# A change to a kernel

A Trainium2 kernel in raw Bass. Each change is traced through the code before it is run; then its result is given, and at the end why.

## The inputs

From the reference program:

~~~python
kernel_name = 'mk_adaln_ffn_d2_seqx_r8_7d9d22'
~~~

The reference program's inputs, by name, type and shape:

~~~text
x: float32 [64, 32, 512]
itok_B_0_7: int32 [64]
itok_B_2182_4065: int32 [64]
itok_B_6_15: int32 [64]
_lenS: int32 [64]
L0_cond_W_sess: float32 [8, 32, 64]
L0_cond_b_sess: float32 [8, 64]
L0_cond_W2: float32 [64, 32]
L0_cond_b2: float32 [32]
L0_ffn_qweight: int32 [64, 512]
L0_ffn_qzeros: int32 [4, 64]
L0_ffn_scales: float16 [4, 512]
L0_ffn_bias: float16 [512]
L1_cond_base_weight: float32 [512, 512]
L1_cond_base_bias: float32 [512]
L1_cond_lora_A_w: float32 [32, 16, 512]
L1_cond_lora_B_w: float32 [32, 512, 16]
L1_ffn_W: float32 [512, 512]
L1_ffn_b: float32 [512]
L1_ffn_A: float32 [512, 32]
L1_ffn_Bmat: float32 [32, 512]
L1_ffn_LiMEs: float32 [8, 32]
~~~

## The kernel

This version passes the check below. Parts that the changes do not touch are left out, as marked.

~~~python
from contextlib import ExitStack
import concourse.bass as bass
from concourse import mybir
F32 = mybir.dt.float32
F32R = mybir.dt.float32r
F16 = mybir.dt.float16
I32 = mybir.dt.int32
ALU = mybir.AluOpType
ACT = mybir.ActivationFunctionType
AX = mybir.AxisListType
P = 128
def adaln_ffn_program(nc, x, sess_ids, seq_lens, lora_ids, chan_counts, W_sess, b_sess, W2, b2,
                      qweight, qzeros, scales, bias16_in, Wb, bb, lora_A, lora_B, W, b, A, Bmat, LiMEs, out):
    NB, C, D = x.shape
    NT = NB * C // P
    BT = P // C
    NS, _, HID = W_sess.shape
    NA, RK, _ = lora_A.shape
    KC = D // P
    R32, NE = A.shape[1], LiMEs.shape[0]
    RH = BT * RK
    NZ = 2 * NE + R32
    ZW = 64
    NX = 2 * KC + 1
    NP = 3 * KC
    EPS, WEPS = 1e-6, 1e-9
    NI = 5
    NW = 4
    x_rows = x.rearrange("b c t -> (b c) t")
    out_rows = out.rearrange("b c t -> (b c) t")
    L_dram = nc.dram_tensor("L_dram", [NA * RK, 2 * D], F32).ap()
    L_z_dram = nc.dram_tensor("L_z_dram", [NA * RK, 2 * ZW], F32).ap()
    with ExitStack() as ctx:
        def sb(name, shape, dt):
            return ctx.enter_context(nc.sbuf_tensor(name, shape, dt))
        def sem(name):
            return ctx.enter_context(nc.semaphore(name))
        x_all = sb("x_all", [P, NT, D], F32)
        xT_all = sb("xT_all", [P, NT, NX, P], F32R)
        AT = sb("AT", [P, NA, KC, 2, RK], F32R)
        G = sb("G", [P, 2, KC, D], F32R)
        WT = sb("WT", [P, 2, KC, D], F32R)
        Wbs = sb("Wbs", [P, 2, KC, D], F32R)
        az = sb("az", [P, 2, 2 * BT, KC, 2, RK], F32R)
        gel = sb("gel", [P, 2, D], F32)
        wide = sb("wide", [P, D], F32)
        W16 = sb("W16", [P, KC, D], F16)
        c16 = sb("c16", [P, D], F16)
        cT16 = sb("cT16", [P, D], F16)
        f16 = sb("f16", [P, D], F16)
        iota16 = sb("iota16", [P, D], F16)
        bias16 = sb("bias16", [P, D], F16)
        wsel = sb("wsel", [P, NW, HID], F32)
        wbd = sb("wbd", [P, 2, 2, HID], F32)
        lz = sb("lz", [P, 2, 2 * ZW], F32R)
        hm2 = sb("hm2", [P, 2, RH], F32)
        zsum = sb("zsum", [P, P], F32)
        mask16 = sb("mask16", [P, D], F16)
# ... lines 59 to 65 left out
        m32 = sb("m32", [P, BT], F32)
        m16 = sb("m16", [P, 2, BT], F32)
        m4 = sb("m4", [P, 4, BT], F32)
        m2 = sb("m2", [P, 2], F32)
        hmask = sb("hmask", [P, BT, RK], F32)
        sel = sb("sel", [P, 5, NT], F32)
        idx_w = sb("idx_w", [P, NT], I32)
        idx_l = sb("idx_l", [P, NT], I32)
        pid_i = sb("pid_i", [P, 4], I32)
        pid_f = sb("pid_f", [P, 4], F32)
        q_shift = sb("q_shift", [P, 1], I32)
        mch = sb("mch", [P, NT, 2], F32)
        bsess = sb("bsess", [P, NT * 2], F32)
        W2bd = sb("W2bd", [P, 2, C], F32)
        b2col = sb("b2col", [P, 1], F32)
        liT = sb("liT", [R32, NE], F32)
        onehot = sb("onehot", [NS, NB], F32)
# ... lines 83 to 94 left out
        def xT_part(tile, n):
            return xT_flat[:, tile * NX * P:tile * NX * P + n]
# ... lines 97 to 114 left out
        b_raw = W16_raw[0:NS, 2 * KC * R32:2 * KC * R32 + HID]
# ... lines 116 to 123 left out
        BD = gel[:, 0, :]
        zw = gel[:, 1, :].rearrange("p (t r) -> p t r", t=NT)
        rt = W16_raw.rearrange("p (i n) -> p i n", n=NT * NE)
        ps = [ctx.enter_context(nc.psum_tensor(f"ps{i}", [P, D], F32)) for i in range(3)]
        ps_ct = ctx.enter_context(nc.psum_tensor("ps_ct", [P, 2 * D], F16))
        ps += [ps_ct[:, :].bitcast(F32)]
        ps += [ctx.enter_context(nc.psum_tensor(f"ps{i}", [P, D], F32)) for i in range(4, 8)]
        ps_hid, ps_c, ps_f, ps_x, ps_z = ps[0:2], ps[2], ps[4], ps[5], ps[6]
        W_bank = ps[0:4]
        ids_f = ps[4][:, 0:4 * NB].rearrange("p (i n) -> p i n", i=4)
        G_bank = ps[4:8]
# ... lines 135 to 139 left out
        dma = {n: sem("dma_" + n) for n in names_dma}
        s_L_st = [sem("L_stored0"), sem("L_stored1")]
        s_Lz_st = sem("L_z_stored")
        s_const, s_masks, s_row, s_idp, s_ids, s_deq, s_qz, s_z16 = (sem(n) for n in (
            "const_ready", "masks_ready", "ids_row", "ids_psum", "ids_ready", "dequant_done", "zero_nibbles", "zeros_f16"))
# ... lines 145 to 150 left out
        s_bsp, s_bs, s_fAp, s_fA, s_D2p, s_Rz = (sem(n) for n in (
            "bsess_psum", "bsess_ready", "fA_psum", "fAT_ready", "D2_psum", "Rz_ready"))
# ... lines 153 to 157 left out
        s_lzd = [sem("lz_in0"), sem("lz_in1")]
        s_Lr = [sem(f"L_rows_in{u}") for u in range(NW)]
        s_az = [sem("az_in0"), sem("az_in1")]
        s_gate, s_wbd = sem("gather_gate"), sem("wbd_ready")
        s_hid, s_gelu, s_cond, s_mask, s_c16, s_ctp, s_cT, s_ffn, s_f16, s_b16, s_x1, s_xTp, s_hi, s_lo = (
            sem(n) for n in ("hid_psum", "gelu_done", "cond_psum", "tmask", "c16_ready", "ct_psum", "cT_ready",
                             "ffn_psum", "f16_ready", "f16_biased", "x1_ready", "x1T_psum", "x1T_hi", "x1T_lo"))
# ... lines 165 to 171 left out
        R_MAX, R_SCALE, R_LOGITS, R_DIFF, R_W, R_WT = 1, 2, 3, 4, 5, 6
        FINISH = [7, 8, 9, 10, 11, 12, 0, 1, 2, 3, 4, 13, 5, 6, 14, 15]
# ... lines 174 to 177 left out
        def row(v):
            return v.rearrange("(a n) -> a n", a=1)
        def in_group(t):
            return "x0" if t < 2 else "x1" if t < 4 else f"x{t // 4 + 1}"
        @block.sync
        def _(sp):
            def load_x(name, a, b):
                sp.dma_start(x_all[:, a:b, :], x_rows[a * P:b * P, :].rearrange("(a p) t -> p a t", p=P)).then_inc(dma[name], 16)
# ... lines 186 to 191 left out
            def load_lB(m):
                sp.dma_start(lB_raw[m].rearrange("p a j r -> p a (j r)"),
                             lora_B[m * (NA // KC):(m + 1) * (NA // KC)].rearrange("a (p j) r -> p a (j r)", j=KC)).then_inc(dma[f"lB{m}"], 16)
# ... lines 195 to 212 left out
            def store_L(m):
                sp.wait_ge(s_Llo, m + 1)
                sp.dma_start(L_dram[m * P:(m + 1) * P, :].rearrange("p (s n) -> p s n", s=2),
                             L_st[m // 2][:, m % 2, :, :].bitcast(F32)).then_inc(s_L_st[m % 2], 16)
# ... lines 217 to 220 left out
            def fetch_az(t):
                if t >= 2:
                    sp.wait_ge(s_hz, t - 1)
                for j in range(BT):
                    a = sp.value_load(ids_i[0:1, 2, BT * t + j:BT * t + j + 1], min_val=0, max_val=NA - 1)
                    sp.dma_start(az[:, t % 2, j:j + 1].rearrange("p j k s r -> p j (k s r)").bitcast(F32),
                                 AT[:, bass.ds(a, 1)].rearrange("p a k s r -> p a (k s r)").bitcast(F32)).then_inc(s_az[t % 2], 16)
# ... lines 228 to 249 left out
        def _(pool):
            count = [0]
            def link(ins):
                count[0] += 1
                ins.then_inc(s_pool, 1)
                pool.wait_ge(s_pool, count[0])
            def band(ap, pattern, width, mult=1, base=0):
                link(nc.gpsimd.affine_select(out=ap, in_=ap, compare_op=ALU.is_ge, fill=0.0, base=base,
                                             pattern=pattern, channel_multiplier=mult))
                link(nc.gpsimd.affine_select(out=ap, in_=ap, compare_op=ALU.is_ge, fill=0.0, base=width - 1 - base,
                                             pattern=[[-s, c] for s, c in pattern], channel_multiplier=-mult))
            nc.gpsimd.memset(ones2[:, :], 1.0).then_inc(s_const, 1)
            link(nc.gpsimd.memset(ident[:, :], 0.0))
            nc.gpsimd.affine_select(out=ident[:, :], in_=ident[:, :], compare_op=ALU.not_equal, fill=1.0, base=0,
# ... lines 264 to 267 left out
            band(m32[:, :], [[-C, BT]], C)
            band(m16[:, :, :], [[-P // 2, 2], [-RK, BT]], RK)
            pool.sem_inc(s_masks, 1)
            link(nc.gpsimd.memset(W2bd[:, :, :], 0.0))
            pool.sem_inc(s_masks, 1)
            nc.gpsimd.iota(iota16[:, :], pattern=[[1, D]], base=0, channel_multiplier=0,
                           allow_small_or_imprecise_dtypes=True)
            nc.gpsimd.memset(hmask[:, :, :], 1.0)
            link(nc.gpsimd.memset(rowsel[:, :], 1.0))
            def gather_w(t):
                u = t % NW
                if t >= NW:
                    pool.wait_ge(s_wbd, t - NW + 1)
                pool.sem_inc(s_gate, 1)
                nc.gpsimd.indirect_dma_start(
                    wsel[:, u, :], None, W_sess.rearrange("s c h -> (s c) h"),
                    bass.IndirectOffsetOnAxis(idx_w[:, t:t + 1], 0)).then_inc(s_wg[u], 16)
            def make_wbd(t):
                pool.wait_ge(s_wg[t % NW], 16 * (t // NW + 1))
                if t >= 2:
                    pool.wait_ge(s_hid, t - 1)
                nc.gpsimd.tensor_tensor(
                    wbd[:, t % 2, :, :], wsel[:, t % NW, :].unsqueeze(1).to_broadcast([P, 2, HID]),
                    mch[:, t, :].unsqueeze(2).to_broadcast([P, 2, HID]), ALU.mult).then_inc(s_wbd, 1)
            def gather_lz(t):
                if t >= 2:
                    pool.wait_ge(s_l48, t - 1)
                pool.sem_inc(s_gate, 1)
                nc.gpsimd.indirect_dma_start(
                    lz[:, t % 2, :].bitcast(F32), None, L_z_dram,
                    bass.IndirectOffsetOnAxis(idx_l[:, t:t + 1], 0)).then_inc(s_lzd[t % 2], 16)
            def gather_L(t):
                u = t % NW
                if t >= NW:
                    pool.wait_ge(s_main, t - NW + 1)
                pool.sem_inc(s_gate, 1)
                nc.gpsimd.indirect_dma_start(
                    L_rows[:, u, :, :].rearrange("p h d -> p (h d)").bitcast(F32), None, L_dram,
                    bass.IndirectOffsetOnAxis(idx_l[:, t:t + 1], 0)).then_inc(s_Lr[u], 16)
            pool.wait_ge(s_ids, 1)
            for t in range(NW):
                gather_w(t)
# ... lines 310 to 333 left out
            pool.sem_inc(s_masks, 1)
            nc.gpsimd.memset(zp[:, :, 3, 2:R32], 0.0).then_inc(s_zones, 1)
            nc.gpsimd.memset(zp[:, :, 3, 0:2], 1.0).then_inc(s_zones, 1)
            for t in range(NI, NT):
                gather_L(t)
        @block.scalar
        def _(act):
            def copy(dst, src):
                return nc.scalar.activation(dst, src, ACT.Copy)
            for i, ids in ((2, lora_ids), (1, seq_lens)):
                act.dma_start(ids_i[0:1, i, :], row(ids)).then_inc(dma["ids"], 16)
            act.dma_start(fA[:, :, :], A.rearrange("(p j) r -> p j r", j=KC)).then_inc(dma["fA"], 16)
            act.dma_start(li_raw[:, :], LiMEs).then_inc(dma["li"], 16)
            act.dma_start(b_raw[:, :], b_sess).then_inc(dma["bsess_in"], 16)
            act.wait_ge(s_masks, 2)
            for h in range(2):
                act.dma_start(W2bd[HID * h:HID * h + HID, h, :], W2).then_inc(dma["w2"], 16)
            act.dma_start(b2col[:, :],
                          b2.rearrange("(n a) -> n a", a=1).unsqueeze(0).to_broadcast([BT, C, 1])).then_inc(dma["w2"], 16)
            act.wait_ge(s_const, 2)
            nc.scalar.activation(small[0:2, 8:9], ident[0:2, 0:1], ACT.Gelu)
            def WT_hi(j):
                act.wait_ge(s_Wtr, j + 1)
                copy(WT[:, 0, j, :], W_bank[j][:, :]).then_inc(s_WThi, 1)
            def Wb_hi(j):
                act.wait_ge(dma[f"Wb{j}"], 16)
                copy(Wbs[:, 0, j, :], Wb_raw[:, j, :]).then_inc(s_Wbhi, 1)
# ... lines 361 to 370 left out
            def lB_hi(m):
                act.wait_ge(dma[f"lB{m}"], 16)
                copy(lBs[:, 0, :, m * P:(m + 1) * P].rearrange("p j (a r) -> p j a r", r=RK),
                     lB_raw[m].rearrange("p a j r -> p j a r")).then_inc(s_lBhi, 1)
            def L_hi(m):
                act.wait_ge(s_Lp, m + 1)
                copy(L_st[m // 2][:, m % 2, 0, :], L_bank[m][:, :]).then_inc(s_Lhi, 1)
            def A_hi(k):
                act.wait_ge(s_Ap, k + 1)
                copy(AT[:, :, k, 0, :], A_bank[k][:, :].rearrange("p (a r) -> p a r", r=RK)).then_inc(s_Ahi, 1)
            def gelu(t):
                act.wait_ge(s_hid, t + 1)
                if t == 0:
                    act.wait_ge(s_bs, 1)
                    act.wait_ge(s_idp, 1)
                else:
                    act.wait_ge(s_cond, t)
                for p in range(2):
                    nc.scalar.activation(gel[:, p, :], ps_hid[p][:, :], ACT.Gelu,
                                         bias=bsess[:, 2 * t + p:2 * t + p + 1]).then_inc(s_gelu, 1)
            def f_copy(t):
                act.wait_ge(s_ffn, t + 1)
                if t == 0:
                    act.wait_ge(s_deq, 1)
                else:
                    act.wait_ge(s_x1, t)
                copy(f16[:, :], ps_f[:, :]).then_inc(s_f16, 1)
            def z_lo(t):
                act.wait_ge(s_hz, t + 1)
                if t > 0:
                    act.wait_ge(s_hTp, t)
                copy(zlo, ps_z[:, P:2 * P]).then_inc(s_zlo, 1)
            def hT_hi(t):
                act.wait_ge(s_hTp, t + 1)
                copy(xT_all[:, t, NX - 1, :], ps_z[:, 2 * P:3 * P]).then_inc(s_hThi, 1)
            def x_hi(t):
                act.wait_ge(s_xTp, t + 1)
                if t == 4:
                    act.wait_ge(s_Lp, KC)
                    act.wait_ge(s_Lzp, 1)
                if t == 8:
                    for m in range(2):
                        act.wait_ge(s_L_st[m], 16 * KC // 2)
                    act.wait_ge(s_Lz_st, 16)
                    act.wait_ge(s_bst, 1)
                    act.wait_ge(s_crowp, 1)
                copy(xT_all[:, t, 0:KC, :].rearrange("p k c -> p (k c)"), ps_x[:, :]).then_inc(s_hi, 1)
            def G_z_hi():
                act.wait_ge(s_Gzp, 1)
                for par in range(2):
                    copy(az[:, par, BT:2 * BT].rearrange("p j k s r -> p k j s r")[:, :, :, 0, :],
                         ps[3][:, 0:KC * ZW].rearrange("p (k j r) -> p k j r", k=KC, r=RK)).then_inc(s_Gzhi, 1)
# ... lines 423 to 469 left out
        def _(dve):
            count = [0]
            def link(ins):
                count[0] += 1
                ins.then_inc(s_chain, 1)
                dve.wait_ge(s_chain, count[0])
            def tt(o, a, bb_, op):
                return nc.vector.tensor_tensor(o, a, bb_, op)
            def ts_(o, a, s1, s2, op0, op1=None):
                return nc.vector.tensor_scalar(o, a, s1, s2, op0, op1) if op1 is not None else \
                    nc.vector.tensor_scalar(o, a, s1, None, op0)
            def stt(o, a, s, c, op0, op1):
                return nc.vector.scalar_tensor_tensor(out=o, in0=a, scalar=s, in1=c, op0=op0, op1=op1)
            def lo_of(dst, src, hi):
                return tt(dst, src, hi.bitcast(F32), ALU.subtract)
            dve.wait_ge(dma["ids"], 64)
            nc.vector.tensor_copy(ids_row, ids_i[0:1, :, :].rearrange("p i n -> p (i n)")).then_inc(s_row, 1)
            dve.wait_ge(s_masks, 1)
            nc.vector.tensor_copy(ident16[:, :], ident[:, :]).then_inc(s_const, 1)
            link(ts_(pid_i[:, 1:2], pid_i[:, 0:1], C - 1, None, ALU.bitwise_and))
            link(ts_(pid_i[:, 2:3], pid_i[:, 0:1], RK - 1, None, ALU.bitwise_and))
            link(ts_(pid_i[:, 3:4], pid_i[:, 0:1], 1, None, ALU.bitwise_and))
            link(nc.vector.tensor_copy(pid_f[:, :], pid_i[:, :]))
            link(ts_(q_shift[:, 0:1], pid_i[:, 3:4], 4, None, ALU.logical_shift_left))
            link(nc.vector.tensor_copy(oddp[:, :], pid_f[:, 3:4]))
            link(tt(m2[:, :], m32[:, 0:2], m32[:, 2:4], ALU.add))
            link(nc.vector.tensor_copy(m4[:, :, :], m32[:, :].unsqueeze(1).to_broadcast([P, 4, BT])))
            link(tt(m4[:, 2, :], m16[:, 0, :], m16[:, 1, :], ALU.add))
            dve.wait_ge(s_idp, 1)
# ... lines 499 to 502 left out
            link(nc.vector.tensor_copy(idx_w[:, :], sel[:, 4, :]))
            link(ts_(sel[:, 4, :], sel[:, 2, :], float(RK), pid_f[:, 2:3], ALU.mult, ALU.add))
            link(nc.vector.tensor_copy(idx_l[:, :], sel[:, 4, :]))
            link(ts_(sel[:, 4, :], sel[:, 3, :], pid_f[:, 1:2], None, ALU.is_gt))
            tt(mch[:, :, :], sel[:, 4, :].unsqueeze(2).to_broadcast([P, NT, 2]),
               m2[:, :].unsqueeze(1).to_broadcast([P, NT, 2]), ALU.mult).then_inc(s_ids, 1)
            ts_(onehot[:, :], ids_f[0:NS, 0, :], pid_f[0:NS, 0:1], None, ALU.is_equal).then_inc(s_ids, 1)
            def WT_lo(j):
                dve.wait_ge(s_WThi, j + 1)
                lo_of(WT[:, 1, j, :], W_bank[j][:, :], WT[:, 0, j, :]).then_inc(s_WTlo, 1)
            def Wb_lo(j):
                dve.wait_ge(s_Wbhi, j + 1)
                lo_of(Wbs[:, 1, j, :], Wb_raw[:, j, :], Wbs[:, 0, j, :]).then_inc(s_Wblo, 1)
# ... lines 516 to 539 left out
            link(nc.vector.tensor_copy(Rz[:, 0, :, NE:2 * NE], d2))
            lo_of(Rz[:, 1, :, NE:2 * NE], d2, Rz[:, 0, :, NE:2 * NE]).then_inc(s_Rz, 1)
            dve.wait_ge(s_bsp, 1)
            nc.vector.tensor_copy(bsess[:, :], ps[1][:, 0:2 * NT]).then_inc(s_bs, 1)
            dve.wait_ge(dma["q"], 16)
            link(ts_(q_i, q_i, q_shift[:, 0:1], None, ALU.logical_shift_right))
            dve.wait_ge(s_z16, 1)
            dve.wait_ge(dma["sc"], 16)
            def unpack(c):
                link(ts_(q_nib[c % 2], q_i, 4 * c, 15, ALU.logical_shift_right, ALU.bitwise_and))
                link(tt(f16[:, :], q_nib[c % 2], zero16[:, :], ALU.subtract))
                return tt(W16[:, c, :], f16[:, :], scale16[:, :], ALU.mult)
            def lB_lo(m):
                rows = slice(m * P, (m + 1) * P)
                dve.wait_ge(s_lBhi, m + 1)
                lo_of(lBs[:, 1, :, rows].rearrange("p j (a r) -> p j a r", r=RK), lB_raw[m].rearrange("p a j r -> p j a r"),
                      lBs[:, 0, :, rows].rearrange("p j (a r) -> p j a r", r=RK)).then_inc(s_lBlo, 1)
            link(unpack(0))
            lB_lo(0)
# ... lines 559 to 566 left out
            def L_lo(m):
                dve.wait_ge(s_Lhi, m + 1)
                lo_of(L_st[m // 2][:, m % 2, 1, :], L_bank[m][:, :], L_st[m // 2][:, m % 2, 0, :]).then_inc(s_Llo, 1)
            def A_lo(k):
                dve.wait_ge(s_Ahi, k + 1)
                lo_of(AT[:, :, k, 1, :], A_bank[k][:, :].rearrange("p (a r) -> p a r", r=RK), AT[:, :, k, 0, :]).then_inc(s_Alo, 1)
            def G_z():
                dve.wait_ge(s_Gzhi, 2)
                gz = ps[3][:, 0:KC * ZW].rearrange("p (k j r) -> p k j r", k=KC, r=RK)
                for par in range(2):
                    dst = az[:, par, BT:2 * BT].rearrange("p j k s r -> p k j s r")
                    lo_of(dst[:, :, :, 1, :], gz, dst[:, :, :, 0, :]).then_inc(s_Gz, 1)
            def bb_and_Bmat():
                dve.wait_ge(dma["bb"], 16)
                bbw = bb_raw[:, :].unsqueeze(2).to_broadcast([P, KC, P])
                link(nc.vector.tensor_copy(bbB[:, 0, :, :], bbw))
                tt(bbB[:, 1, :, :], bbw, bbB[:, 0, :, :].bitcast(F32), ALU.subtract).then_inc(s_bbB, 1)
                dve.wait_ge(dma["Bm"], 16)
                link(ts_(bm_raw[:, :], bm_raw[:, :], 0.5, None, ALU.mult))
                link(nc.vector.tensor_copy(Bstk[:, :], bm_raw[:, :]))
                lo_of(Bstk[P // 2:P, :], bm_raw[P // 2:P, :], Bstk[P // 2:P, :]).then_inc(s_Bm_split, 1)
            def L_z():
                dve.wait_ge(s_Lzp, 1)
                lzp = ps[7][:, 0:KC * ZW].rearrange("p (m w) -> p m w", w=ZW)
                link(nc.vector.tensor_copy(Lz_st[:, :, 0, :], lzp))
                lo_of(Lz_st[:, :, 1, :], lzp, Lz_st[:, :, 0, :]).then_inc(s_Lz, 1)
            def constant_z():
                dve.wait_ge(s_czp, 1)
                dve.wait_ge(dma["bz_in"], 16)
                link(nc.vector.tensor_copy(cz[:, :], ps_z[:, 0:NZ]))
                tt(cz[:, 0:NE], cz[:, 0:NE], bz[:, :], ALU.add).then_inc(s_cz, 1)
            def constant_row():
                dve.wait_ge(s_crowp, 1)
                dve.wait_ge(dma["crow_in"], 16)
                tt(crow, crow, ps[7][:, :], ALU.add).then_inc(s_crow, 1)
            def constant_rows_of_Bstk(step):
                last = slice(3 * R32, P)
                if step == 0:
                    dve.wait_ge(s_crow, 1)
                    dve.wait_ge(s_masks, 4)
                    link(nc.vector.tensor_copy(f32r_row[last, :], crow[last, :]))
                if step == 1:
                    link(lo_of(crow[last, :], crow[last, :], f32r_row[last, :]))
                if step == 2:
                    link(ts_(crow[last, :], crow[last, :], rowsel[last, 1:2], None, ALU.mult))
                if step == 3:
                    stt(Bstk[last, :], f32r_row[last, :].bitcast(F32), rowsel[last, 0:1], crow[last, :],
                        ALU.mult, ALU.add).then_inc(s_bst, 1)
            def sum_hz(t):
                dve.wait_ge(s_zlo, t + 1)
                tt(zsum[:, :], ps_z[:, 0:P], zlo, ALU.add).then_inc(s_zsum, 1)
            def mask_h(t):
                dve.wait_ge(s_zsum, t + 1)
                if t > 0:
                    dve.wait_ge(s_hTp, t)
                tt(hm2[:, :, :], zsum[:, 0:RH].unsqueeze(1).to_broadcast([P, 2, RH]),
                   hmask[:, :, :].rearrange("p j r -> p (j r)").unsqueeze(1).to_broadcast([P, 2, RH]), ALU.mult).then_inc(s_hm, 1)
            def f_bias(t):
                dve.wait_ge(s_f16, t + 1)
                if t == 0:
                    dve.wait_ge(dma["bias"], 16)
                tt(f16[:, :], f16[:, :], bias16[:, :], ALU.add).then_inc(s_b16, 1)
            def make_x1(t):
                dve.wait_ge(s_b16, t + 1)
                tt(x_all[:, t, :], x_all[:, t, :], f16[:, :], ALU.add).then_inc(s_x1, 1)
            def time_mask(t):
                if t > 0:
                    dve.wait_ge(s_c16, t)
                ts_(mask16[:, :], iota16[:, :], sel[:, 1, t:t + 1], None, ALU.is_lt).then_inc(s_mask, 1)
            def make_c(t):
                dve.wait_ge(s_cond, t + 1)
                dve.wait_ge(s_mask, t + 1)
                if t == 0:
                    dve.wait_ge(dma["w2"], 16 * 3)
                else:
                    dve.wait_ge(s_ctp, t)
                stt(c16[:, :], ps_c[:, :], b2col[:, :], mask16[:, :], ALU.add, ALU.mult).then_inc(s_c16, 1)
            def hT_lo(t):
                dve.wait_ge(s_hThi, t + 1)
                lo = slice(P // 2, P)
                lo_of(xT_all[lo, t, NX - 1, :], ps_z[lo, 2 * P:3 * P], xT_all[lo, t, NX - 1, :]).then_inc(s_hTlo, 1)
            def add_z(t):
                dve.wait_ge(s_l48, t + 1)
                tt(zall[:, t, :], zsum[:, ZW:ZW + NZ], ps_z[:, 3 * P:3 * P + NZ], ALU.add).then_inc(s_zc, 1)
            def cT_copy(t):
                dve.wait_ge(s_ctp, t + 1)
                if t > 0:
                    dve.wait_ge(s_ffn, t)
                nc.vector.tensor_copy(cT16[:, :], ps_ct[:, 0:D]).then_inc(s_cT, 1)
            def x_lo(t):
                dve.wait_ge(s_hi, t + 1)
                lo_of(xT_all[:, t, KC:2 * KC, :].rearrange("p k c -> p (k c)"), ps_x[:, :],
                      xT_all[:, t, 0:KC, :].rearrange("p k c -> p (k c)")).then_inc(s_lo, 1)
            def add_main(t):
                dve.wait_ge(s_main, t + 1)
                tt(x_all[:, t, :], x_all[:, t, :], main_bank[t][:, :], ALU.add).then_inc(s_evac, 1)
            dve.wait_ge(s_masks, 3)
            time_mask(0)
            make_c(0)
            time_mask(1)
# ... lines 667 to 723 left out
            def signal(ins):
                steps[0] += 1
                ins.then_inc(s_rv, 1)
                dve.wait_ge(s_rv, steps[0])
            ne3 = [P, NT, NE]
            def v(i):
                return rt[:, i, :].rearrange("p (t e) -> p t e", e=NE)
            def col(i):
                return rt[:, 7, i * NT:(i + 1) * NT]
            def bc(ap):
                return ap.unsqueeze(2).to_broadcast(ne3)
# ... lines 735 to 749 left out
            link(nc.vector.tensor_reduce(col(0), v(0), AX.X, ALU.max))
            signal(tt(v(0), v(0), bc(col(0)), ALU.subtract))
            dve.wait_ge(dma["lrow"], 16)
            dve.wait_ge(s_masks, 5)
            link(tt(BD.rearrange("p (t r) -> p t r", t=NT), blk[:, :, 0:1].to_broadcast([P, NT, R32]),
                    lrow[:, :].unsqueeze(1).to_broadcast([P, NT, R32]), ALU.mult))
            dve.wait_ge(s_ra, 1)
# ... lines 757 to 795 left out
        def _(pe):
# ... lines 797 to 816 left out
            def D2():
                pe.wait_ge(s_fA, 1)
                pe.wait_ge(s_WTlo, KC - 1)
                for j in range(KC):
                    last = mm(ps[2][:, j * NE:(j + 1) * NE], fAT[:, j, :], liT[:, :], start=j == 0, stop=j == KC - 1,
                              skip_group_check=True)
                last.then_inc(s_D2p, 1)
            def b_session():
                pe.wait_ge(dma["bsess_in"], 16)
                oh = onehot[:, :].rearrange("s (n a) -> s a n", a=2)
                for a in range(2):
                    last = mm(ps[1][HID * a:HID * a + HID, 0:2 * NT], b_raw[:, :], oh[:, a, :], start=True, stop=True)
                last.then_inc(s_bsp, 1)
            def G_products(j):
                pe.wait_ge(s_WTlo, j + 1)
                pe.wait_ge(s_Wblo, j + 1)
                if j == 0:
                    pe.wait_ge(s_ids, 2)
                for k in range(KC):
                    if j == 0 and k == 2:
                        pe.wait_ge(s_fA, 1)
                    for q, (a, c) in enumerate(pairs):
                        last = mm(G_bank[k][:, :], Wbs[:, a, j, k * P:(k + 1) * P], WT[:, c, j, :],
                                  start=j == 0 and q == 0, stop=j == KC - 1 and q == 2, skip_group_check=True)
                    if j == KC - 1:
                        last.then_inc(s_Gp, 1)
            def z_columns(bank, operand, done):
                pe.wait_ge(s_Rz, 1)
                pe.wait_ge(s_WTlo, KC)
                for j in range(KC):
                    for q, (a, c) in enumerate(pairs):
                        last = mm(bank[0:ZW, :], Rz[:, a, j, :], operand[:, c, j, :], start=j == 0 and q == 0, stop=j == KC - 1 and q == 2)
                last.then_inc(done, 1)
            def z_back(bank, copied, done):
                pe.wait_ge(copied, 1)
                for m in range(KC):
                    last = nc.tensor.transpose(bank[:, m * ZW:(m + 1) * ZW], z_T[:, m * P:(m + 1) * P], ident[0:ZW, 0:ZW])
                last.then_inc(done, 1)
            def L(m, done):
                rows = slice(m * P, (m + 1) * P)
                pe.wait_ge(s_lBlo, m + 1)
                pe.wait_ge(*done)
                for j in range(KC):
                    for q, (a, c) in enumerate(pairs):
                        last = mm(L_bank[m][:, :], lBs[:, a, j, rows], WT[:, c, j, :],
                                  start=j == 0 and q == 0, stop=j == KC - 1 and q == 2)
                last.then_inc(s_Lp, 1)
            def A_transposes(k, done):
                if k == 0:
                    pe.wait_ge(dma["lA"], 16)
                pe.wait_ge(*done)
                for m in range(KC):
                    last = nc.tensor.transpose(A_bank[k][:, m * P:(m + 1) * P], lA_raw[:, m, k * P:(k + 1) * P], ident[:, :])
                last.then_inc(s_Ap, 1)
            def constant(dst, rhs, done):
                for j in range(KC):
                    for q, (a, c) in enumerate(pairs):
                        last = mm(dst, bbB[:, a, j, :], rhs(c, j), start=j == 0 and q == 0, stop=j == KC - 1 and q == 2)
                last.then_inc(done, 1)
            def hidden(t):
                pe.wait_ge(s_wbd, t + 1)
                pe.wait_ge(dma[in_group(t)], 16)
                if t == 0:
                    pe.wait_ge(s_bs, 1)
                else:
                    pe.wait_ge(s_gelu, 2 * t)
                for p in range(2):
                    half = slice(P // 2 * p, P // 2 * (p + 1))
                    last = mm(ps_hid[p][:, :], wbd[half, t % 2, :, :].rearrange("p a h -> p (a h)"), x_all[half, t, :],
                              start=True, stop=True)
                last.then_inc(s_hid, 1)
            def cond(t):
                pe.wait_ge(s_gelu, 2 * t + 2)
                if t == 0:
                    pe.wait_ge(dma["w2"], 16 * 3)
                    pe.wait_ge(s_Rz, 1)
                else:
                    pe.wait_ge(s_c16, t)
                for p in range(2):
                    last = mm(ps_c[2 * C * p:2 * C * p + 2 * C, :], W2bd[:, :, :].rearrange("p a s -> p (a s)"),
                              gel[:, p, :], start=True, stop=True)
                last.then_inc(s_cond, 1)
            def c_transposes(t):
                pe.wait_ge(s_c16, t + 1)
                if t == 0:
                    pe.wait_ge(s_const, 3)
                    pe.wait_ge(s_Gz, 2)
                else:
                    pe.wait_ge(s_cT, t)
                for c in range(KC):
                    last = nc.tensor.transpose(ps_ct[:, c * P:(c + 1) * P],
                                               c16[:, :].rearrange("p (m k) -> p k m", k=KC)[:, c, :], ident16[:, :])
                last.then_inc(s_ctp, 1)
            def ffn(t):
                pe.wait_ge(s_cT, t + 1)
                if t == 0:
                    pe.wait_ge(s_deq, 1)
                    pe.wait_ge(s_Llo, 1)
                else:
                    pe.wait_ge(s_f16, t)
                for c in range(KC):
                    last = mm(ps_f[:, :], cT16[:, c * P:(c + 1) * P], W16[:, c, :], start=c == 0, stop=c == KC - 1)
                last.then_inc(s_ffn, 1)
            def x1_transposes(t):
                pe.wait_ge(s_x1, t + 1)
                if t == 0:
                    pe.wait_ge(s_Alo, 3)
                else:
                    pe.wait_ge(s_lo, t)
                for k in range(KC):
                    last = nc.tensor.transpose(ps_x[:, k * P:(k + 1) * P], x_all[:, t, k * P:(k + 1) * P], ident[:, :])
                last.then_inc(s_xTp, 1)
            def h_and_z(t):
                pe.wait_ge(s_lo, t + 1)
                pe.wait_ge(s_az[t % 2], 16 * BT * (t // 2 + 1))
                if t == 0:
                    pe.wait_ge(s_cz, 1)
                    pe.wait_ge(s_Gz, 2)
                else:
                    pe.wait_ge(s_zc, t)
                for k in range(KC):
                    if k == KC - 1:
                        for kk in range(KC):
                            mm(ps_z[:, 0:P], xT_all[:, t, KC + kk, :], az[:, t % 2, :, kk, 0, :],
                               start=False, stop=False, skip_group_check=True)
                    last = mm(ps_z[:, 0:2 * P], xT_all[:, t, k, :], az[:, t % 2, :, k, :, :].rearrange("p j s r -> p s j r"),
                              start=k == 0, stop=k == KC - 1, skip_group_check=True)
                last.then_inc(s_hz, 1)
            def h_transpose(t):
                pe.wait_ge(s_hm, t + 1)
                nc.tensor.transpose(ps_z[:, 2 * P:3 * P], hm2[:, :, :].rearrange("p a r -> p (a r)"), ident[:, :]).then_inc(s_hTp, 1)
            def h_to_z(t):
                pe.wait_ge(s_hTlo, t + 1)
                pe.wait_ge(s_lzd[t % 2], 16 * (t // 2 + 1))
                for c in range(2):
                    last = mm(ps_z[:, 3 * P:3 * P + ZW], xT_all[:, t, NX - 1, :], lz[:, t % 2, c * ZW:(c + 1) * ZW],
                              start=c == 0, stop=c == 1, skip_group_check=True)
                last.then_inc(s_l48, 1)
            def main(t, first, n):
                dst = main_bank[t][:, :]
                for i in range(first, first + n):
                    if i < NP:
                        j, (a, c) = i // 3, pairs[i % 3]
                        if t == 0 and i == 0:
                            pe.wait_ge(s_Glo, KC)
                            pe.wait_ge(s_crow, 1)
                        mm(dst, xT_all[:, t, a * KC + j, :], G[:, c, j, :], start=i == 0, stop=False, skip_group_check=True)
                    else:
                        if i == NP:
                            pe.wait_ge(s_Lr[t % NW], 16 * (t // NW + 1))
                        last = mm(dst, xT_all[:, t, NX - 1, :], L_rows[:, t % NW, i - NP, :], start=False,
                                  stop=i == NP + 1, skip_group_check=True)
                        if i == NP + 1:
                            last.then_inc(s_main, 1)
            G_products(0)
            D2()
            b_session()
            G_products(1)
            G_products(2)
            hidden(0)
            G_products(3)
            z_columns(ps[3], Wbs, s_GzTp)
            cond(0)
            L(0, (s_Glo, 1))
            z_back(ps[3], s_GzT, s_Gzp)
            A_transposes(0, (s_Glo, 2))
            A_transposes(1, (s_Glo, 3))
            hidden(1)
            pe.wait_ge(s_lBlo, KC)
            pe.wait_ge(s_Glo, 4)
            z_columns(ps[7], lBs, s_LzTp)
# ... lines 988 to 991 left out
            cond(1)
            z_back(ps[7], s_LzT, s_Lzp)
            L(1, (s_Alo, 4))
            x1_transposes(0)
            c_transposes(1)
            hidden(2)
            L(2, (s_Lz, 1))
            ffn(1)
            cond(2)
# ... lines 1001 to 1008 left out
            constant(ps[7][:, :], lambda c, j: WT[:, c, j, :], s_crowp)
            h_transpose(0)
            for n in range(3, NT):
                t, at = n // 3 - 1, 5 * (n % 3)
                hidden(n)
                h_to_z(n - 3)
                ffn(n - 1)
                h_and_z(n - 2)
                cond(n)
                if n % 3 == 0 and t > 0:
                    pe.wait_ge(s_evac, t)
                main(t, at, 3 if n % 3 < 2 else 2)
                x1_transposes(n - 1)
                h_transpose(n - 2)
                main(t, at + (3 if n % 3 < 2 else 2), 2)
                c_transposes(n)
            main(4, 5, 4)
            h_to_z(NT - 3)
            ffn(NT - 1)
            h_and_z(NT - 2)
            main(4, 9, 5)
            x1_transposes(NT - 1)
            h_transpose(NT - 2)
            pe.wait_ge(s_gelu, 2 * NT)
            main(5, 0, 7)
            h_to_z(NT - 2)
            main(5, 7, 3)
            h_and_z(NT - 1)
            main(5, 10, 4)
            h_transpose(NT - 1)
            pe.wait_ge(s_gelu, 2 * NT)
            main(6, 0, 5)
            h_to_z(NT - 1)
            main(6, 5, 7)
            pe.wait_ge(s_rv, R_MAX)
            mm(ps[6][0:2, 0:P], small[:, 0:2], ident[:, :], start=True, stop=True).then_inc(s_rp, 1)
            main(6, 12, 2)
            pe.wait_ge(s_c16, NT)
            main(7, 0, 4)
            pe.wait_ge(s_rv, R_SCALE)
            mm(ps[6][:, 0:2], ones2[:, :], small[0:2, 6:8], start=True, stop=True).then_inc(s_rp, 1)
            main(7, 4, 10)
            pe.wait_ge(s_cT, NT)
            main(8, 0, 14)
            pe.wait_ge(s_evac, 5)
            main(9, 0, 14)
            pe.wait_ge(s_f16, NT)
            main(10, 0, 2)
            pe.wait_ge(s_rv, R_W)
# ... lines 1058 to 1063 left out
            def z_transposes(q):
                pe.wait_ge(s_zs, q + 1)
                if q >= 2:
                    pe.wait_ge(s_zTs, q - 1)
                for i in range(4):
                    last = nc.tensor.transpose(ps[5 + q % 2][:, i * P:(i + 1) * P],
                                               zp[:, 4 * q + i, :, :].rearrange("p a r -> p (a r)"), ident[:, :])
                last.then_inc(s_zTp, 1)
# ... lines 1072 to 1083 left out
            def delta(t, after=None):
                pe.wait_ge(s_zTs, t // 4 + 1)
                if after is not None:
                    pe.wait_ge(s_fin, finished[after])
                mm(delta_bank[t][:, :], zT[:, t, :], Bstk[:, :], start=t < 7, stop=True, skip_group_check=True).then_inc(s_zmm, 1)
# ... lines 1089 to 1108 left out
INPUTS = ['x', 'itok_B_0_7', 'itok_B_2182_4065', 'itok_B_6_15', '_lenS',
# ... lines 1110 to 1113 left out
def kernel(**inputs):
# ... lines 1115 to 1119 left out
    for name in INPUTS:
        a = np.ascontiguousarray(inputs[name])
        arrays["in_" + name] = a
        args.append(nc.dram_tensor("in_" + name, a.shape, mybir.dt.from_np(a.dtype), kind="ExternalInput").ap())
    args.append(nc.dram_tensor("out_0", inputs["x"].shape, mybir.dt.float32, kind="ExternalOutput").ap())
# ... lines 1125 to 1127 left out
~~~

## The check

Each version is built for the chip and then run in the instruction-level simulator with its race detector on. The run must end, and the outputs must be finite and agree with the reference within bounds. A version can fail by a data race, a semaphore race, a deadlock, NaN or inf, wrong values, a read of memory that it has not written, or a refusal by the build. The simulator fills memory that was never written with NaN and refuses most reads of bytes that still belong to an earlier tile.

## Change 1, to the kernel above

~~~diff
--- before.py
+++ after.py
@@ -51,7 +51,7 @@
         iota16 = sb("iota16", [P, D], F16)
         bias16 = sb("bias16", [P, D], F16)
         wsel = sb("wsel", [P, NW, HID], F32)
-        wbd = sb("wbd", [P, 2, 2, HID], F32)
+        wch = sb("wch", [P, 2, HID], F32)
         lz = sb("lz", [P, 2, 2 * ZW], F32R)
         hm2 = sb("hm2", [P, 2, RH], F32)
         zsum = sb("zsum", [P, P], F32)
@@ -66,7 +66,6 @@
         m32 = sb("m32", [P, BT], F32)
         m16 = sb("m16", [P, 2, BT], F32)
         m4 = sb("m4", [P, 4, BT], F32)
-        m2 = sb("m2", [P, 2], F32)
         hmask = sb("hmask", [P, BT, RK], F32)
         sel = sb("sel", [P, 5, NT], F32)
         idx_w = sb("idx_w", [P, NT], I32)
@@ -74,9 +73,9 @@
         pid_i = sb("pid_i", [P, 4], I32)
         pid_f = sb("pid_f", [P, 4], F32)
         q_shift = sb("q_shift", [P, 1], I32)
-        mch = sb("mch", [P, NT, 2], F32)
-        bsess = sb("bsess", [P, NT * 2], F32)
-        W2bd = sb("W2bd", [P, 2, C], F32)
+        mch = sb("mch", [P, NT], F32)
+        bsess = sb("bsess", [P, NB], F32)
+        W2h = sb("W2h", [P, C], F32)
         b2col = sb("b2col", [P, 1], F32)
         liT = sb("liT", [R32, NE], F32)
         onehot = sb("onehot", [NS, NB], F32)
@@ -128,7 +127,14 @@
         ps_ct = ctx.enter_context(nc.psum_tensor("ps_ct", [P, 2 * D], F16))
         ps += [ps_ct[:, :].bitcast(F32)]
         ps += [ctx.enter_context(nc.psum_tensor(f"ps{i}", [P, D], F32)) for i in range(4, 8)]
-        ps_hid, ps_c, ps_f, ps_x, ps_z = ps[0:2], ps[2], ps[4], ps[5], ps[6]
+        ps_f, ps_x, ps_z = ps[4], ps[5], ps[6]
+        HD = D // 2
+        gel_q = gel[:, :, :].rearrange("p a (b n) -> p (a b) n", b=2)
+        c_half = [ps[2][:, 0:HD], ps[0][:, HD:D]]
+        def hid_out(t, q):
+            if t < 3:
+                return ps[q % 2][:, HD * (q // 2):HD * (q // 2) + HD]
+            return ps[(0, 1, 2, 4)[q]][:, 0:HD]
         W_bank = ps[0:4]
         ids_f = ps[4][:, 0:4 * NB].rearrange("p (i n) -> p i n", i=4)
         G_bank = ps[4:8]
@@ -268,8 +274,6 @@
             band(m32[:, :], [[-C, BT]], C)
             band(m16[:, :, :], [[-P // 2, 2], [-RK, BT]], RK)
             pool.sem_inc(s_masks, 1)
-            link(nc.gpsimd.memset(W2bd[:, :, :], 0.0))
-            pool.sem_inc(s_masks, 1)
             nc.gpsimd.iota(iota16[:, :], pattern=[[1, D]], base=0, channel_multiplier=0,
                            allow_small_or_imprecise_dtypes=True)
             nc.gpsimd.memset(hmask[:, :, :], 1.0)
@@ -287,8 +291,7 @@
                 if t >= 2:
                     pool.wait_ge(s_hid, t - 1)
                 nc.gpsimd.tensor_tensor(
-                    wbd[:, t % 2, :, :], wsel[:, t % NW, :].unsqueeze(1).to_broadcast([P, 2, HID]),
-                    mch[:, t, :].unsqueeze(2).to_broadcast([P, 2, HID]), ALU.mult).then_inc(s_wbd, 1)
+                    wch[:, t % 2, :], wsel[:, t % NW, :], mch[:, t:t + 1].to_broadcast([P, HID]), ALU.mult).then_inc(s_wbd, 1)
             def gather_lz(t):
                 if t >= 2:
                     pool.wait_ge(s_l48, t - 1)
@@ -345,9 +348,8 @@
             act.dma_start(fA[:, :, :], A.rearrange("(p j) r -> p j r", j=KC)).then_inc(dma["fA"], 16)
             act.dma_start(li_raw[:, :], LiMEs).then_inc(dma["li"], 16)
             act.dma_start(b_raw[:, :], b_sess).then_inc(dma["bsess_in"], 16)
-            act.wait_ge(s_masks, 2)
             for h in range(2):
-                act.dma_start(W2bd[HID * h:HID * h + HID, h, :], W2).then_inc(dma["w2"], 16)
+                act.dma_start(W2h[HID * h:HID * h + HID, :], W2).then_inc(dma["w2"], 16)
             act.dma_start(b2col[:, :],
                           b2.rearrange("(n a) -> n a", a=1).unsqueeze(0).to_broadcast([BT, C, 1])).then_inc(dma["w2"], 16)
             act.wait_ge(s_const, 2)
@@ -385,9 +387,9 @@
                     act.wait_ge(s_idp, 1)
                 else:
                     act.wait_ge(s_cond, t)
-                for p in range(2):
-                    nc.scalar.activation(gel[:, p, :], ps_hid[p][:, :], ACT.Gelu,
-                                         bias=bsess[:, 2 * t + p:2 * t + p + 1]).then_inc(s_gelu, 1)
+                for q in ((0, 1, 2, 3) if t < 3 else (3, 2, 0, 1)):
+                    nc.scalar.activation(gel_q[:, q, :], hid_out(t, q), ACT.Gelu,
+                                         bias=bsess[:, BT * t + q:BT * t + q + 1]).then_inc(s_gelu, 1)
             def f_copy(t):
                 act.wait_ge(s_ffn, t + 1)
                 if t == 0:
@@ -492,7 +494,6 @@
             link(nc.vector.tensor_copy(pid_f[:, :], pid_i[:, :]))
             link(ts_(q_shift[:, 0:1], pid_i[:, 3:4], 4, None, ALU.logical_shift_left))
             link(nc.vector.tensor_copy(oddp[:, :], pid_f[:, 3:4]))
-            link(tt(m2[:, :], m32[:, 0:2], m32[:, 2:4], ALU.add))
             link(nc.vector.tensor_copy(m4[:, :, :], m32[:, :].unsqueeze(1).to_broadcast([P, 4, BT])))
             link(tt(m4[:, 2, :], m16[:, 0, :], m16[:, 1, :], ALU.add))
             dve.wait_ge(s_idp, 1)
@@ -503,9 +504,7 @@
             link(nc.vector.tensor_copy(idx_w[:, :], sel[:, 4, :]))
             link(ts_(sel[:, 4, :], sel[:, 2, :], float(RK), pid_f[:, 2:3], ALU.mult, ALU.add))
             link(nc.vector.tensor_copy(idx_l[:, :], sel[:, 4, :]))
-            link(ts_(sel[:, 4, :], sel[:, 3, :], pid_f[:, 1:2], None, ALU.is_gt))
-            tt(mch[:, :, :], sel[:, 4, :].unsqueeze(2).to_broadcast([P, NT, 2]),
-               m2[:, :].unsqueeze(1).to_broadcast([P, NT, 2]), ALU.mult).then_inc(s_ids, 1)
+            ts_(mch[:, :], sel[:, 3, :], pid_f[:, 1:2], None, ALU.is_gt).then_inc(s_ids, 1)
             ts_(onehot[:, :], ids_f[0:NS, 0, :], pid_f[0:NS, 0:1], None, ALU.is_equal).then_inc(s_ids, 1)
             def WT_lo(j):
                 dve.wait_ge(s_WThi, j + 1)
@@ -540,7 +539,7 @@
             link(nc.vector.tensor_copy(Rz[:, 0, :, NE:2 * NE], d2))
             lo_of(Rz[:, 1, :, NE:2 * NE], d2, Rz[:, 0, :, NE:2 * NE]).then_inc(s_Rz, 1)
             dve.wait_ge(s_bsp, 1)
-            nc.vector.tensor_copy(bsess[:, :], ps[1][:, 0:2 * NT]).then_inc(s_bs, 1)
+            nc.vector.tensor_copy(bsess[:, :], ps[1][:, 0:NB]).then_inc(s_bs, 1)
             dve.wait_ge(dma["q"], 16)
             link(ts_(q_i, q_i, q_shift[:, 0:1], None, ALU.logical_shift_right))
             dve.wait_ge(s_z16, 1)
@@ -603,7 +602,7 @@
                 last = slice(3 * R32, P)
                 if step == 0:
                     dve.wait_ge(s_crow, 1)
-                    dve.wait_ge(s_masks, 4)
+                    dve.wait_ge(s_masks, 3)
                     link(nc.vector.tensor_copy(f32r_row[last, :], crow[last, :]))
                 if step == 1:
                     link(lo_of(crow[last, :], crow[last, :], f32r_row[last, :]))
@@ -640,7 +639,10 @@
                     dve.wait_ge(dma["w2"], 16 * 3)
                 else:
                     dve.wait_ge(s_ctp, t)
-                stt(c16[:, :], ps_c[:, :], b2col[:, :], mask16[:, :], ALU.add, ALU.mult).then_inc(s_c16, 1)
+                for u in range(2):
+                    part = slice(HD * u, HD * u + HD)
+                    last = stt(c16[:, part], c_half[u], b2col[:, :], mask16[:, part], ALU.add, ALU.mult)
+                last.then_inc(s_c16, 1)
             def hT_lo(t):
                 dve.wait_ge(s_hThi, t + 1)
                 lo = slice(P // 2, P)
@@ -660,7 +662,7 @@
             def add_main(t):
                 dve.wait_ge(s_main, t + 1)
                 tt(x_all[:, t, :], x_all[:, t, :], main_bank[t][:, :], ALU.add).then_inc(s_evac, 1)
-            dve.wait_ge(s_masks, 3)
+            dve.wait_ge(s_masks, 2)
             time_mask(0)
             make_c(0)
             time_mask(1)
@@ -823,16 +825,15 @@
                 last.then_inc(s_D2p, 1)
             def b_session():
                 pe.wait_ge(dma["bsess_in"], 16)
-                oh = onehot[:, :].rearrange("s (n a) -> s a n", a=2)
-                for a in range(2):
-                    last = mm(ps[1][HID * a:HID * a + HID, 0:2 * NT], b_raw[:, :], oh[:, a, :], start=True, stop=True)
+                for u in range(2):
+                    last = mm(ps[1][HID * u:HID * u + HID, 0:NB], b_raw[:, :], onehot[:, :], start=True, stop=True)
                 last.then_inc(s_bsp, 1)
-            def G_products(j):
+            def G_products(j, ks=range(KC)):
                 pe.wait_ge(s_WTlo, j + 1)
                 pe.wait_ge(s_Wblo, j + 1)
                 if j == 0:
                     pe.wait_ge(s_ids, 2)
-                for k in range(KC):
+                for k in ks:
                     if j == 0 and k == 2:
                         pe.wait_ge(s_fA, 1)
                     for q, (a, c) in enumerate(pairs):
@@ -873,28 +874,32 @@
                     for q, (a, c) in enumerate(pairs):
                         last = mm(dst, bbB[:, a, j, :], rhs(c, j), start=j == 0 and q == 0, stop=j == KC - 1 and q == 2)
                 last.then_inc(done, 1)
-            def hidden(t):
+            def hidden(t, batches):
                 pe.wait_ge(s_wbd, t + 1)
                 pe.wait_ge(dma[in_group(t)], 16)
                 if t == 0:
                     pe.wait_ge(s_bs, 1)
                 else:
-                    pe.wait_ge(s_gelu, 2 * t)
-                for p in range(2):
-                    half = slice(P // 2 * p, P // 2 * (p + 1))
-                    last = mm(ps_hid[p][:, :], wbd[half, t % 2, :, :].rearrange("p a h -> p (a h)"), x_all[half, t, :],
-                              start=True, stop=True)
-                last.then_inc(s_hid, 1)
+                    pe.wait_ge(s_gelu, BT * t)
+                    pe.wait_ge(s_c16, t)
+                if t >= 3:
+                    pe.wait_ge(s_f16, t - 1)
+                for u in range(2):
+                    for q in batches:
+                        rows = slice(C * q, C * q + C)
+                        last = mm(hid_out(t, q)[HID * u:HID * u + HID, :], wch[rows, t % 2, :],
+                                  x_all[rows, t, HD * u:HD * u + HD], start=True, stop=True)
+                if BT - 1 in batches:
+                    last.then_inc(s_hid, 1)
             def cond(t):
-                pe.wait_ge(s_gelu, 2 * t + 2)
+                pe.wait_ge(s_gelu, BT * t + BT)
                 if t == 0:
                     pe.wait_ge(dma["w2"], 16 * 3)
                     pe.wait_ge(s_Rz, 1)
-                else:
-                    pe.wait_ge(s_c16, t)
-                for p in range(2):
-                    last = mm(ps_c[2 * C * p:2 * C * p + 2 * C, :], W2bd[:, :, :].rearrange("p a s -> p (a s)"),
-                              gel[:, p, :], start=True, stop=True)
+                for q in range(BT):
+                    for u in range(2):
+                        half = slice(HID * u, HID * u + HID)
+                        last = mm(c_half[u][C * q:C * q + C, :], W2h[half, :], gel_q[half, q, :], start=True, stop=True)
                 last.then_inc(s_cond, 1)
             def c_transposes(t):
                 pe.wait_ge(s_c16, t + 1)
@@ -914,6 +919,8 @@
                     pe.wait_ge(s_Llo, 1)
                 else:
                     pe.wait_ge(s_f16, t)
+                if 2 <= t < NT - 1:
+                    pe.wait_ge(s_gelu, BT * (t + 1) + 1)
                 for c in range(KC):
                     last = mm(ps_f[:, :], cT16[:, c * P:(c + 1) * P], W16[:, c, :], start=c == 0, stop=c == KC - 1)
                 last.then_inc(s_ffn, 1)
@@ -973,15 +980,18 @@
             b_session()
             G_products(1)
             G_products(2)
-            hidden(0)
-            G_products(3)
+            hidden(0, (0, 1))
+            G_products(3, (0,))
+            hidden(0, (2, 3))
+            G_products(3, (1, 2, 3))
             z_columns(ps[3], Wbs, s_GzTp)
             cond(0)
             L(0, (s_Glo, 1))
             z_back(ps[3], s_GzT, s_Gzp)
             A_transposes(0, (s_Glo, 2))
+            hidden(1, (0, 1))
             A_transposes(1, (s_Glo, 3))
-            hidden(1)
+            hidden(1, (2, 3))
             pe.wait_ge(s_lBlo, KC)
             pe.wait_ge(s_Glo, 4)
             z_columns(ps[7], lBs, s_LzTp)
@@ -992,9 +1002,10 @@
             cond(1)
             z_back(ps[7], s_LzT, s_Lzp)
             L(1, (s_Alo, 4))
+            c_transposes(1)
+            hidden(2, (0, 1))
             x1_transposes(0)
-            c_transposes(1)
-            hidden(2)
+            hidden(2, (2, 3))
             L(2, (s_Lz, 1))
             ffn(1)
             cond(2)
@@ -1009,34 +1020,37 @@
             constant(ps[7][:, :], lambda c, j: WT[:, c, j, :], s_crowp)
             h_transpose(0)
             for n in range(3, NT):
-                t, at = n // 3 - 1, 5 * (n % 3)
-                hidden(n)
+                t, i = n // 3 - 1, n % 3
+                hidden(n, range(BT))
                 h_to_z(n - 3)
+                if i > 0:
+                    main(t, 5 * i - 2, 2)
+                elif t > 0:
+                    main(t - 1, NP, 2)
                 ffn(n - 1)
                 h_and_z(n - 2)
                 cond(n)
-                if n % 3 == 0 and t > 0:
+                if i == 0 and t > 0:
                     pe.wait_ge(s_evac, t)
-                main(t, at, 3 if n % 3 < 2 else 2)
+                main(t, 5 * i, 3 if i < 2 else 2)
                 x1_transposes(n - 1)
                 h_transpose(n - 2)
-                main(t, at + (3 if n % 3 < 2 else 2), 2)
                 c_transposes(n)
-            main(4, 5, 4)
+            main(4, 3, 6)
             h_to_z(NT - 3)
             ffn(NT - 1)
             h_and_z(NT - 2)
             main(4, 9, 5)
             x1_transposes(NT - 1)
             h_transpose(NT - 2)
-            pe.wait_ge(s_gelu, 2 * NT)
+            pe.wait_ge(s_c16, NT)
             main(5, 0, 7)
             h_to_z(NT - 2)
             main(5, 7, 3)
             h_and_z(NT - 1)
             main(5, 10, 4)
             h_transpose(NT - 1)
-            pe.wait_ge(s_gelu, 2 * NT)
+            pe.wait_ge(s_gelu, BT * NT)
             main(6, 0, 5)
             h_to_z(NT - 1)
             main(6, 5, 7)
~~~

### Trace

1. Hunks in order.
 - SBUF: `wbd` becomes `wch [P,2,HID]`; `m2` goes; `mch` is `[P,NT]`, `bsess` `[P,NB]`; `W2bd` becomes `W2h [P,C]`.
 - - PSUM: `c_half` (ps[2] columns 0:256, ps[0] columns 256:512) and `hid_out` (banks 0/1 for t<3, banks 0,1,2,4 after); `gel_q` is a view of the SBUF tensor `gel`.
 - Pool: the `W2bd` memset and one `pool.sem_inc(s_masks, 1)` go; `make_wbd` writes `wch`.
 - ACT: the wait on `s_masks` 2 goes; W2 is loaded into `W2h`; `gelu` makes four increments.
 - DVE: `m2` goes; `mch` is one compare; `bsess` copies NB columns; `s_masks` waits change 4 to 3 and 3 to 2; `make_c` has two parts.
 - PE: `b_session`, `G_products(j, ks)`, `hidden(t, batches)`, `cond`, an `ffn` wait, and the schedule of `hidden`, `c_transposes(1)` and `main`.

2. Sizes. `m32[:, 0:2]` plus `m32[:, 2:4]` gives BT=4, so C=32. `FINISH` has 16 entries, so NT=16 and NB=64. The two halves `HID*h` give HID=64. KC=4 and D=512 follow from four 128-column transposes per bank; HD=256.

3. Values through the new layout. `wch[32q+c]` is the gathered row for batch q, channel c, masked by `sel[:, 3, :] > pid_f[:, 1:2]`. The matmul contracts 32 rows and puts hidden unit h for time half u at partition 64u+h. `b_session` writes the same bias in both halves, column 4t+q, which is what `bias=bsess[:, BT * t + q...]` takes. `cond` contracts `W2h[half]` with `gel_q[half, q]` into rows 32q of `c_half[u]`. `make_c` writes columns 256u. The arithmetic agrees.

4. Operands. `wch`, `wsel` and `mch` are SBUF operands on GpSimd, and `mch[:, t:t+1]` broadcasts to `[P, HID]`. `W2h` is filled by two DMAs, counted in `dma["w2"]` 48 with `b2col`; `cond(0)` waits for 48. With no memset left, the removed `s_masks` 2 wait protects nothing. `mch` is written before `s_ids` 1, which Pool awaits. These close.

5. Do two row tiles meet in one bank? The Trainium skill's PSUM page says different row tiles may not write one bank at the same time. For t<3, q=0 and q=2 share ps[0], q=1 and q=3 share ps[1]. Each call takes (0,1) or (2,3), so each bank has one row tile per call. Between the calls stand `G_products(3, (0,))`, `A_transposes(1)` and `x1_transposes(0)`, all over the full 128 rows. For t>=3 the four banks differ. In `cond`, u=0 goes only to ps[2] and u=1 only to ps[0]. No collision shows.

6. Reuse of banks. At t=3, q=2 overwrites ps[2] after `s_c16` 3, and q=3 overwrites ps[4] after `s_f16` 2, so `f_copy(1)` is done. `ffn(2)` waits `s_gelu` 4*3+1=13; the ACT order for t=3 starts with q=3, so 13 means ps[4] has been read. At n=15, `ffn(14)` waits 61, with the same meaning. `ffn(15)` follows no further `hidden`. `cond(t)` waits 4t+4, so all reads of ps[0] and ps[2] are over. `main(5)` now awaits `s_c16` 16 and `main(6)` awaits 64 gelus. This holds if ACT reaches `gelu(n)` before `f_copy(n-1)`; that order lies in lines left out.

7. `main` pieces for t=0: n=3 does 0-2; n=4 does 3-4 and 5-7; n=5 does 8-9 and 10-11; n=6 does 12-13, ahead of the `s_evac` 1 wait. A middle tile, t=1: n=6 does 0-2, and the same pattern ends with n=9 doing 12-13. The last, t=4: n=15 does 0-2, then 3-8 and 9-13. Every product is issued once. `add_main` and `x_lo` positions on DVE are left out, so whether the later `s_main` or the earlier `c_transposes(1)` closes a cycle cannot be read.

8. Waits on `s_hid` and `s_wbd`: only the call containing batch 3 increments `s_hid`, once per t, and `make_wbd(t)` waits t-1 before reusing slot t%2. `hidden(1)` newly waits `s_c16` 1, produced by `make_c(0)` after `cond(0)`, which PE issued earlier. Printed DVE code before `make_c(0)` uses nothing that PE issues after `hidden(1)`. That closes as far as printed.

9. The count of `s_masks`. Before: Pool's first increment follows `m16`, the second follows `W2bd`, matching the waits 1 (DVE) and 2 (ACT). After those came waits 3 (`iota16`, `hmask`), 4 (`rowsel`) and 5 (`blk`). The last printed `pool.sem_inc(s_masks, 1)` stands just before the `zp` memsets. Removing the second increment lowers every later number by one. The diff turns 3 into 2 and 4 into 3. Is 5 turned into 4?

10. The line is `dve.wait_ge(s_masks, 5)`, after `dve.wait_ge(dma["lrow"], 16)` and ahead of the write of `BD` that reads `blk`. No hunk touches it; the DVE hunks end at `dve.wait_ge(s_masks, 2)` before `time_mask(0)`. With the increments numbered as the old waits number them, the final value becomes 4.

11. Could a spare increment exist? Pool lines 310 to 333 are left out, so the total is not printed. The other renumbered waits fit one increment per awaited stage, with `blk` as the fifth and last. After the last printed increment, only `s_zones` increments and `gather_L` follow on Pool, none of which raises `s_masks`. On this numbering DVE stops at 5 for ever.

12. What depends on it: the `BD` product and all later routing steps sit behind this wait on DVE. PE then waits on `s_rv` at `R_W`, and the final stages wait in turn. The run cannot end.

13. Forecast: the layout, bank sharing and gelu counts hold. The stale `dve.wait_ge(s_masks, 5)` against a semaphore that loses one increment is the first fault, and it holds on every schedule if the old total was five. Secondary risk is a cycle through the unseen ACT and DVE orders, of the same kind. A deadlock is expected.

Verdict before the run: it deadlocks (chance of passing: 14 in 100).

### Result

The version failed with a data race.

~~~text
PsumBankConflict: PSUM bank conflict (core 0): PE WRITE(ps0) and the earlier PE WRITE(ps0) both use PSUM bank 0, partitions 0-31, and nothing orders them: the earlier instruction is PE instruction #65 and engine PE is only synchronized with PE instructions through #40. PSUM collision: two Tensor Engine matmuls from different row tiles (stationary operands at SBUF partitions 0 and 64, tiling mode 32x64) write the same PSUM bank quadrant (partitions 0-63 and 0-63) without ordering. The PE array runs different row tiles of one tiling mode concurrently; on trn2 this is NRT error 1004 (PSUM_COLLISION) at 4 or more fp32 columns per matmul and silently wrong sums at 1-2 columns.
Prior Instruction I-2639 :  PE Matmult wait:S[bsess_ready]>=1 out=[dt.float32@ps0_set:[[512, 64], [1, 256]]] in=[dt.float32@x_all_set:[[8192, 32], [1, 256]], dt.float32@wch_set:[[128, 32], [1, 64]]] start_tensor_calc=True stop_tensor_calc=True tile_size=(32, 64) tile_position=(0, 0) 
Current Instruction I-2651 :  PE Matmult wait:S[bsess_ready]>=1 out=[dt.float32@ps0_set+256:[[512, 64], [1, 256]]] in=[dt.float32@x_all_set+524288:[[8192, 32], [1, 256]], dt.float32@wch_set+8192:[[128, 32], [1, 64]]] start_tensor_calc=True stop_tensor_calc=True tile_size=(32, 64) tile_position=(64, 0) 
~~~

## Trying a fix

The later write (I-2651) takes `x_all` and `wch` from partition 64 and writes ps0 at column 256: batch 2, `u=0`, of `hidden(0, (2, 3))`. The earlier one (I-2639), PE instruction #65, is batch 0 from partition 0. Both fill ps0 partitions 0-63, because the new `hid_out` pairs q and q+2 in one bank. Between them `G_products(3, (0,))` gives only queue order; PE's knowledge of itself ends at #40. Step 5 took such interposed work as sufficient. The second call must wait for completion of the first; the same holds for `hidden(1)` and `hidden(2)`, so the cure belongs inside `hidden`. For t>=3 the banks differ. Separately, steps 9 to 11 hold: the removed Pool increment likely leaves `s_masks` one short of the stale wait for 5.

~~~diff
--- before.py
+++ after.py
@@ -166,4 +166,5 @@
         s_az = [sem("az_in0"), sem("az_in1")]
         s_gate, s_wbd = sem("gather_gate"), sem("wbd_ready")
+        s_hid01 = sem("hid_first_pair")
         s_hid, s_gelu, s_cond, s_mask, s_c16, s_ctp, s_cT, s_ffn, s_f16, s_b16, s_x1, s_xTp, s_hi, s_lo = (
             sem(n) for n in ("hid_psum", "gelu_done", "cond_psum", "tmask", "c16_ready", "ct_psum", "cT_ready",
@@ -753,5 +754,5 @@
             signal(tt(v(0), v(0), bc(col(0)), ALU.subtract))
             dve.wait_ge(dma["lrow"], 16)
-            dve.wait_ge(s_masks, 5)
+            dve.wait_ge(s_masks, 4)
             link(tt(BD.rearrange("p (t r) -> p t r", t=NT), blk[:, :, 0:1].to_broadcast([P, NT, R32]),
                     lrow[:, :].unsqueeze(1).to_broadcast([P, NT, R32]), ALU.mult))
@@ -885,4 +886,6 @@
                 if t >= 3:
                     pe.wait_ge(s_f16, t - 1)
+                if 0 not in batches:
+                    pe.wait_ge(s_hid01, t + 1)
                 for u in range(2):
                     for q in batches:
@@ -892,4 +895,6 @@
                 if BT - 1 in batches:
                     last.then_inc(s_hid, 1)
+                else:
+                    last.then_inc(s_hid01, 1)
             def cond(t):
                 pe.wait_ge(s_gelu, BT * t + BT)
~~~

Calls with batches (0, 1) raise `s_hid01` on their last matmul, once for each t below 3, and each (2, 3) call waits for t+1, so every earlier row tile has finished. The producer always precedes its wait on PE, so no cycle is added. Changing 5 to 4 follows the lost increment. One more semaphore is needed. The main risk is a deadlock through left-out ACT, DVE or Pool order, for example around the later `main` pieces. Chance of passing: 72 in 100.

The patched version passed the check.

The run confirms that `s_hid01` gives the order which the check asked for; the patched version was not run on a chip. This cures the fault: the split schedule stays, and only the freedom of batches 2 and 3 to start before batches 0 and 1 finish is given up. The change of the `s_masks` wait from 5 to 4 rests on a guess at left-out Pool lines, and no run tested that hunk alone.

## Why change 1 failed

The rule is on the Trainium skill's PSUM page: different row tiles may not write one bank at the same time, and software must order them. Before the change, each half of the rows had its own bank, `ps_hid[p]`, reused only after `s_gelu`.

The skill's TensorE page says that matmuls complete in program order, so one increment on the last matmul of a call covers all of that call.

Direct overlap on a chip gives error 1004; whether the full-row matmuls in between would prevent it is left open here.

The trace in hindsight. Step 5 named the right rule and the right banks, then closed them wrongly: "Between the calls stand `G_products(3, (0,))`, `A_transposes(1)` and `x1_transposes(0)`, all over the full 128 rows." It assumed that full-row instructions separate two row tiles, while the PSUM page asks for synchronization. The printed `hidden` shows waits on `s_wbd`, the input DMA and `s_bs` at t = 0, none raised by the earlier call. At t = 1 and 2, both calls await the same old `s_gelu` and `s_c16` values, so the later call gains no order there either.

Steps 9 to 12 argued for a separate fault, the stale `dve.wait_ge(s_masks, 5)`. The patched version waits for 4 and passes. That the failing version would have hung there is likely but was not run, because the race stopped it earlier. Step 13 therefore ranked wrongly: the hidden matmuls of t = 0 come long before the routing code. Its statement that the bank sharing holds repeats the error of step 5.

To carry over. When a change lets matmuls from different row tiles of one tiling mode write one bank, list the writers of each bank and quadrant by row tile and tiling mode and find, for each pair from different row tiles of one tiling mode, an order through the earlier one's completion. Writers from the same row tile need no such wait. Full-row matmuls issued between them do not count as that order.
